# A change to a kernel

A Trainium2 kernel in raw Bass. Each change is traced through the code before it is run; then its result is given, and at the end why.

## The inputs

From the reference program:

~~~python
kernel_name = 'mk_perceiver_d2_seqx_r8_8bb12e'
~~~

The reference program's inputs, by name, type and shape:

~~~text
x: float32 [2, 128, 256]
ctx_512: float32 [2, 2048, 64]
L0_xattn_Wq: float32 [256, 256]
L0_xattn_Wkv_expand: float32 [512, 64]
L0_xattn_Wout: float32 [256, 256]
L0_attn_W_qkvz: float32 [12288, 256]
L0_attn_W_ba: float32 [64, 256]
L0_attn_conv_w: float32 [8192, 4]
L0_attn_dt_bias: float32 [32]
L0_attn_A_log: float32 [32]
L0_attn_norm_w: float32 [128]
L0_attn_W_out: float32 [256, 4096]
L0_ffn_w1: float32 [1024, 256]
L0_ffn_w2: float32 [256, 1024]
L1_xattn_Wq: float32 [2048, 256]
L1_xattn_w_kc_q: float32 [16, 128, 192]
L1_xattn_w_kc_kv: float32 [16, 128, 64]
L1_xattn_W_qr: float32 [16, 192, 64]
L1_xattn_W_kr: float32 [16, 64, 64]
L1_xattn_Wo: float32 [256, 2048]
L1_attn_W_kv_down: float32 [256, 64]
L1_attn_W_k_nope: float32 [64, 512]
L1_attn_W_k_rope: float32 [64, 256]
L1_attn_W_v: float32 [64, 512]
L1_attn_W_q_down: float32 [256, 192]
L1_attn_W_q_nope: float32 [192, 2048]
L1_attn_W_q_rope: float32 [192, 1024]
L1_attn_W_o: float32 [2048, 256]
L1_ffn_Wg: float32 [8, 256]
L1_ffn_W1: float32 [896, 256]
L1_ffn_W2: float32 [256, 896]
L1_ffn_W3: float32 [896, 256]
L1_ffn_A1: float32 [8, 32, 256]
L1_ffn_B1: float32 [8, 896, 32]
L1_ffn_A2: float32 [8, 32, 896]
L1_ffn_B2: float32 [8, 256, 32]
L1_ffn_A3: float32 [8, 32, 256]
L1_ffn_B3: float32 [8, 896, 32]
~~~

## The kernel

This version passes the check below. Parts that the changes do not touch are left out, as marked.

~~~python
from contextlib import ExitStack
import concourse.bass as bass
from concourse import mybir
F32 = mybir.dt.float32
BF16 = mybir.dt.bfloat16
U32 = mybir.dt.uint32
ALU = mybir.AluOpType
ACT = mybir.ActivationFunctionType
AX = mybir.AxisListType.X
P = 128
B = 2
D = 256
DC = D // P
TOK = B * P
CTX = 2048
LAT = 64
MASKED = -1e30
A_H, A_HD, A_PAD = 16, 16, 32
G_QK, G_V, G_HD, TAPS = 16, 32, 128, 4
RATIO = G_V // G_QK
# ... lines 21 to 23 left out
C_IN = 1024
ROUND = 12582912.0
X_H, X_K, X_CQ, X_R = 16, 128, 192, 64
XQ = X_CQ // 2
KT = CTX // P
E_H, E_KV, E_REP, E_NOPE, E_ROPE, E_V = 16, 4, 4, 128, 64, 128
# ... lines 30 to 32 left out
C_ID = 0
# ... lines 34 to 47 left out
        self.eng, self.sem, self.n, self.at, self.per = eng, sem, 0, None, 0
# ... lines 49 to 52 left out
    def enter(self, i, first, per):
        self.at, self.per, self.start = i, per, self.n
        self.n -= first * per
        self.shift = first * per
    def leave(self, turns):
        used = self.n + self.shift - self.start
        assert used == self.per, used
        self.n, self.at = self.start + self.per * turns, None
def build(nc, a, upto=6):
    ctx = ExitStack()
    def sem(name):
        return ctx.enter_context(nc.semaphore(name))
    def sb(name, shape, dt=F32):
        return ctx.enter_context(nc.sbuf_tensor(name, shape, dt))
    with ctx:
        bk = [ctx.enter_context(nc.psum_tensor(f"bank{i}", [P, 512], F32))[:] for i in range(4)]
        scores = ctx.enter_context(nc.psum_tensor("scores", [P, 4, 512], F32))
        bk += [scores[:, i, :] for i in range(4)]
        X = sb("X", [P, B, D])
# ... lines 72 to 80 left out
        ident = cst[:, C_ID:C_ID + P]
        env = dict(locals())
# ... lines 83 to 118 left out
        env.update(ln_vector=ln_vector, ln_gpsimd=ln_gpsimd, ln_tensor=ln_tensor, ln_scalar=ln_scalar, turned=turned)
        kept, bc = ctx.enter_context(ExitStack()), ctx.enter_context(ExitStack())
        def sb_kept(name, shape, dt=F32):
            return kept.enter_context(nc.sbuf_tensor(name, shape, dt))
        def sb_bc(name, shape, dt=F32):
            return bc.enter_context(nc.sbuf_tensor(name, shape, dt))
        env["w_d"] = early_d(a, sb_kept, sb_bc, sem, nc, env["pool_link"])
# ... lines 126 to 140 left out
            def _(sp):
                sp.dma_start(X[:], a["x"].rearrange("b t d -> t b d")).then_inc(s["x_in"], 16)
                sp.dma_start(cst[:, 0:C_LV], a["cst"][:, 0:C_LV]).then_inc(s["cst_in"], 16)
                sp.wait_ge(s["x_in"], 16)
                sp.wait_ge(s["cst_in"], 16)
            @block.vector
            def _(dve):
                dve.memset(ones[:], 1.0)
                dve.memset(mhalf[:], -0.5)
# ... lines 150 to 161 left out
                    def _(dve):
                        for used in env["used"]:
                            dve.sem_clear(used)
        with nc.Block() as block:
            @block.sync
            def _(sp):
                sp.dma_start(a["out"].rearrange("b t d -> t b d"), X[:]).then_inc(s["out_done"], 16)
                sp.wait_ge(s["out_done"], 16)
def stage_a(nc, a, env, own):
    X, xnT, bk, ident, cst, s = (env[k] for k in ("X", "xnT", "bk", "ident", "cst", "s"))
    link = env["dve_link"]
    def sb(name, shape, dt=F32):
        return own.enter_context(nc.sbuf_tensor("a_" + name, shape, dt))
    def sem(name):
        env["used"].append(own.enter_context(nc.semaphore("a_" + name)))
        return env["used"][-1]
    HG = A_H // 4
    ctxT = sb("ctxT", [LAT, B, P])
    wq = sb("wq", [P, DC, D])
    wkv = sb("wkv", [LAT, 2 * D])
    wo = sb("wo", [P, DC, D])
# ... lines 183 to 187 left out
    S = sb("S", [P, B, 4, 4, P])
    nmax = sb("nmax", [P, B, 4, 4])
    sums = sb("sums", [P, B, 4, 4])
# ... lines 191 to 195 left out
    sc_mm, sc_masked, nmax_done, exp_done, tr_mm, tr_cp = (sem(n) for n in "sc_mm sc_masked nmax_done exp_done tr_mm tr_cp".split())
    rec_done, pv_mm, o_cp, ot_mm, ot_cp, y_mm = (sem(n) for n in "rec_done pv_mm o_cp ot_mm ot_cp y_mm".split())
    with nc.Block() as block:
        @block.sync
        def _(sp):
            for t, d in ((ctxT, "a_ctxT"), (wq, "a_wq"), (wkv, "a_wkv"), (wo, "a_wo")):
                sp.dma_start(t[:], a[d]).then_inc(loads, 16)
            env["prefetch"](sp, "a")
        @block.gpsimd
        def _(pool):
            pool.memset(wq_pad[:], 0.0).then_inc(padded, 1)
            pool.memset(wk_pad[:], 0.0).then_inc(padded, 1)
            env["ln_gpsimd"](0)
            pool.wait_ge(padded, 2)
            pool.wait_ge(loads, 64)
            pool.tensor_copy(wk_pad[:, :, 0:A_HD], wkv[:, 0:D].rearrange("p (h e) -> p h e", h=A_H)).then_inc(padded, 1)
            for c in range(DC):
                pool.tensor_copy(wq_pad[:, c, :, 0:A_HD],
                                 wq[:, c, :].rearrange("p (h e) -> p h e", h=A_H)).then_inc(padded, 1)
        @block.tensor
        def _(pe):
# ... lines 217 to 238 left out
            for b in range(B):
                for j in range(4):
                    rows = slice(32 * j, 32 * j + 32)
# ... lines 242 to 271 left out
        def _(act):
            env["ln_scalar"](0)
            for n in range(4):
                act.wait_ge(kq_mm, n + 1)
                dst = (kT if n < 2 else qT)[:, 2 * (n % 2):2 * (n % 2) + 2, :].rearrange("p m t -> p (m t)")
                act.copy(dst, bk[1 + n]).then_inc(kq_cp, 1)
            for b in range(B):
                for j in range(4):
                    act.wait_ge(nmax_done, 4 * b + j + 1)
                    for m in range(HG):
                        last = act.activation(S[:, b, j, m, :], S[:, b, j, m, :], ACT.Exp,
                                              bias=nmax[:, b, j, m:m + 1], accum_out=sums[:, b, j, m:m + 1])
                    last.then_inc(exp_done, 1)
            act.wait_ge(ot_mm, 1)
            act.copy(oT[:].rearrange("p c t -> p (c t)"), bk[1]).then_inc(ot_cp, 1)
        @block.vector
        def _(dve):
# ... lines 289 to 314 left out
def early_b(a, sb, sem):
    w = dict(
        slab=[sb(f"b_slab{x}", [P, SLAB]) for x in range(2)], wz=[sb(f"b_wz{x}", [P, DC, 2 * P]) for x in range(2)],
        wo=[sb(f"b_wo{x}", [P, RATIO, D]) for x in range(2)], wba=sb("b_wba", [P, DC, 2 * G_V]),
        dtb=sb("b_dtb", [P, G_V]), alog=sb("b_alog", [P, G_V]), normw=sb("b_normw", [P, 1]),
        w_in=sem("b_w_in"), small_in=sem("b_small_in"), slab_in=[sem(f"b_slab_in{x}") for x in range(2)],
# ... lines 321 to 332 left out
def stage_b(nc, a, env, own):
    X, xnT, bk, ident, cst, s, mhalf, ones = (env[k] for k in ("X", "xnT", "bk", "ident", "cst", "s", "mhalf", "ones"))
    vlink, plink, alink = env["dve_link"], env["pool_link"], env["act_link"]
# ... lines 336 to 340 left out
    def sb(name, shape, dt=F32):
        return own.enter_context(nc.sbuf_tensor("b_" + name, shape, dt))
    def two(name, shape):
        return [sb(f"{name}{x}", shape) for x in range(2)]
    def sem(name):
        env["used"].append(own.enter_context(nc.semaphore("b_" + name)))
        return env["used"][-1]
    w = env["w_b"]
    slab, wz, wo, wba, dtb, alog, normw = w["slab"], w["wz"], w["wo"], w["wba"], w["dtb"], w["alog"], w["normw"]
    w_in, small_in, slab_in, wz_in, wo_in = w["w_in"], w["small_in"], w["slab_in"], w["wz_in"], w["wo_in"]
# ... lines 351 to 388 left out
    with nc.Block() as block:
        @block.sync
        def _(sp):
# ... lines 392 to 415 left out
        def _(pool):
# ... lines 417 to 437 left out
            def body(i, more):
                if more:
                    for x in range(2):
                        pool.wait_ge(y_mm, 12 * i + 2 * LAST - 1 + x)
                        pool.tensor_tensor(T[x][:], I4[:], I4[:], ALU.mult).then_inc(t_reset, 1)
                    norm(i + 1)
                else:
                    env["w_d"]["rotate_latents"]()
                for x in range(2):
                    pool.wait_ge(h_var, 2 * i + x + 1)
                    pool.tensor_tensor(hr[x][:], hv[x][:], mhalf[:, 0:4], ALU.pow).then_inc(h_pow, 1)
            loop(pool, body)
        @block.tensor
        def _(pe):
# ... lines 452 to 466 left out
            def project(i, x, chunks=range(4)):
                if 0 in chunks:
                    pe.wait_ge(slab_in[x], 16 * i + 16)
                    if x or not isinstance(i, int) or i > 0:
                        pe.wait_ge(pads_cp, 2 * i + x)
                for ch in chunks:
                    for c in range(DC):
                        last = pe.matmul(PJ[ch // 2][:, ch % 2 * TOK:(ch % 2 + 1) * TOK],
                                         slab[x][:, (c * 4 + ch) * P:(c * 4 + ch + 1) * P], xnT[:, c, :],
                                         start=(c == 0), stop=(c == DC - 1))
                if 3 in chunks:
                    last.then_inc(proj_mm, 1)
# ... lines 479 to 550 left out
            def body(i, more):
# ... lines 552 to 635 left out
        def _(act):
# ... lines 637 to 655 left out
            def squares(i):
                for x in range(2):
                    act.wait_ge(qk_mm, 2 * i + x + 1)
                    for q in range(2):
                        for b in range(B):
                            n = 2 * q + b
                            last = act.activation(yc[x][:, q, b, :], [PZ, PY][x][:, n * P:(n + 1) * P], ACT.Square,
                                                  accum_out=ssq[:, x, q, b:b + 1])
# ... lines 664 to 692 left out
            def body(i, more):
# ... lines 694 to 738 left out
        def _(dve):
# ... lines 740 to 795 left out
            def keys(i):
# ... lines 797 to 828 left out
            def body(i, more):
# ... lines 830 to 877 left out
def early_c(a, sb, sem):
    w = dict(w=[sb("c_w1", [P, DC * C_IN]), sb("c_w2", [P, C_IN // P * D])], w_in=sem("c_w_in"))
    def load(sp):
        sp.dma_start(w["w"][0][:], a["c_w1"].rearrange("p c n -> p (c n)")).then_inc(w["w_in"], 16)
        sp.dma_start(w["w"][1][:], a["c_w2"].rearrange("p c n -> p (c n)")).then_inc(w["w_in"], 16)
    w["load"] = load
    return w
def stage_c(nc, a, env, own):
    X, bk, cst, s, xn, mhalf, ones = (env[k] for k in ("X", "bk", "cst", "s", "xn", "mhalf", "ones"))
    link, alink, plink = env["dve_link"], env["act_link"], env["pool_link"]
    FC = C_IN // P
    def sb(name, shape, dt=F32):
        return own.enter_context(nc.sbuf_tensor("c_" + name, shape, dt))
    def sem(name):
        env["used"].append(own.enter_context(nc.semaphore("c_" + name)))
        return env["used"][-1]
    w, w_in = env["w_c"]["w"], env["w_c"]["w_in"]
# ... lines 895 to 898 left out
    H, xs, xr = sb("H", [P, B, C_IN]), sb("xs", [P, B, C_IN]), sb("xr", [P, B, C_IN])
# ... lines 900 to 902 left out
    wsum_done, tot_mm, wq_done, sq_done, ss_done, rn_done = (sem(n) for n in "wsum_done tot_mm wq_done sq_done ss_done rn_done".split())
    xq_done, tr_mm, tr_cp, h_mm, h_done, f_done, y_mm, idb = (sem(n) for n in "xq_done tr_mm tr_cp h_mm h_done f_done y_mm idb".split())
    TOT = [bk[1][:, 0:1], bk[7][:, 0:1]]
    with nc.Block() as block:
        @block.gpsimd
        def _(pool):
            env["ln_gpsimd"](2)
            pool.wait_ge(ss_done, 1)
            pool.tensor_tensor(rn[:, 0, :], ssg[:, 0, :], mhalf[:, 0:B], ALU.pow).then_inc(rn_done, 1)
            for b in range(B):
                pool.wait_ge(ss_done, b + 2)
                pool.tensor_tensor(rn[:, 1, b:b + 1], ssg[:, 1, b:b + 1], mhalf[:, 0:1], ALU.pow).then_inc(rn_done, 1)
        @block.scalar
        def _(act):
            act.wait_ge(w_in, 32)
            act.activation(wr[0][:], w[0][:], ACT.Abs, accum_out=wsum[:, 0:1]).then_inc(wsum_done, 1)
            act.wait_ge(s["ln_xn"], B * 3)
            for b in range(B):
                act.activation(xs[:, b, 0:D], xn[:, b, :], ACT.Square, accum_out=ss[:, 0, b:b + 1]).then_inc(sq_done, 1)
            act.activation(wr[1][:], w[1][:], ACT.Abs, accum_out=wsum[:, 1:2]).then_inc(wsum_done, 1)
            act.wait_ge(tr_mm, 1)
            act.copy(xqT[:, 0:DC, :].rearrange("p c t -> p (c t)"), bk[0].bitcast(BF16)[:, 0:DC * TOK]).then_inc(tr_cp, 1)
            act.wait_ge(f_done, 1)
            for b in range(B):
                act.wait_ge(h_mm, b + 1)
                for n in range(2):
                    alink(act.activation(H[:, b, n * 512:(n + 1) * 512], bk[2 + 2 * b + n], ACT.Gelu, scale=f[:, 0, b:b + 1]))
                act.activation(H[:, b, :], H[:, b, :], ACT.Gelu).then_inc(h_done, 1)
                act.wait_ge(h_done, b + 1)
                act.activation(xs[:, b, :], H[:, b, :], ACT.Square, accum_out=ss[:, 1, b:b + 1]).then_inc(sq_done, 1)
            for n in range(2):
                act.wait_ge(tr_mm, 2 + n)
                act.copy(xqT[:, 4 * n:4 * n + 4, :].rearrange("p c t -> p (c t)"), bk[n].bitcast(BF16)).then_inc(tr_cp, 1)
        @block.tensor
        def _(pe):
# ... lines 938 to 946 left out
            last.then_inc(tr_mm, 1)
# ... lines 948 to 956 left out
            for n in range(2):
# ... lines 958 to 961 left out
                last.then_inc(tr_mm, 1)
# ... lines 963 to 968 left out
            last.then_inc(y_mm, 1)
        @block.vector
        def _(dve):
            dve.tensor_copy(identb[:], cst[:, C_ID:C_ID + P]).then_inc(idb, 1)
            env["ln_vector"](2)
            def quantise(k, src, n, first, end, turn):
                bs = slice(first, end)
                dve.wait_ge(sq_done, B * k + end)
                dve.tensor_scalar(ssg[:, k, bs], ss[:, k, bs], 1e-24, None, ALU.max).then_inc(ss_done, 1)
                dve.wait_ge(rn_done, turn)
                for b in range(first, end):
                    link(dve.tensor_scalar(xs[:, b, 0:n], src[:, b, :], rn[:, k, b:b + 1], float(n) ** 0.5, ALU.mult, ALU.mult))
                link(dve.tensor_reduce(am[:, k, bs], xs[:, bs, 0:n], AX, ALU.max, apply_absolute_value=True))
                link(dve.tensor_scalar(am[:, k, bs], am[:, k, bs], 1e-5, None, ALU.max))
                link(dve.reciprocal(sc[:, k, bs], am[:, k, bs]))
                link(dve.tensor_scalar(sc[:, k, bs], sc[:, k, bs], 127.0, None, ALU.mult))
                for b in range(first, end):
                    link(dve.tensor_scalar(xr[:, b, 0:n], xs[:, b, 0:n], sc[:, k, b:b + 1], ROUND, ALU.mult, ALU.add))
                    link(dve.tensor_scalar(xr[:, b, 0:n], xr[:, b, 0:n], -ROUND, 127.0, ALU.add, ALU.min))
                    dve.tensor_scalar(xq[:, b, 0:n], xr[:, b, 0:n], -128.0, None, ALU.max).then_inc(xq_done, 1)
            def product_scale(k):
                dve.tensor_scalar(f[:, k, :], am[:, k, :], wmean[:, k:k + 1], 1.0 / 127.0, ALU.mult, ALU.mult).then_inc(f_done, 1)
            def quantise_weights(k):
                dve.wait_ge(tot_mm, k + 1)
                link(dve.tensor_scalar(wmean[:, k:k + 1], TOT[k], 1.0 / (C_IN * D), 1e-5, ALU.mult, ALU.max))
                link(dve.reciprocal(wscale[:, k:k + 1], wmean[:, k:k + 1]))
                link(dve.tensor_scalar(wr[k][:], w[k][:], wscale[:, k:k + 1], ROUND, ALU.mult, ALU.add))
                link(dve.tensor_scalar(wr[k][:], wr[k][:], -ROUND, 1.0, ALU.add, ALU.min))
                dve.tensor_scalar(wq[k][:], wr[k][:], -1.0, None, ALU.max).then_inc(wq_done, 1)
            quantise_weights(0)
            quantise(0, xn, D, 0, B, 1)
            product_scale(0)
            quantise_weights(1)
            for b in range(B):
                quantise(1, H, C_IN, b, b + 1, b + 2)
            product_scale(1)
            dve.wait_ge(f_done, 2)
            dve.wait_ge(y_mm, 1)
            for b in range(B):
# ... lines 1008 to 1014 stand in the diff
    def load(sp):
        sp.dma_start(w["raw"][:], a["d_ctx"]).then_inc(w["raw_in"], 16)
        sp.dma_start(w["rope"][:], a["rope"]).then_inc(w["rope_in"], 16)
        for x in range(2):
            sp.dma_start(w["w128"][x][:], a["d_w128"][x]).then_inc(w["w_in"][x], 16)
            sp.dma_start(w["w64"][x][:], a["d_w64"][x]).then_inc(w["w_in"][x], 16)
    def rotate_latents():
        HL = LAT // 2
        cos, sin = (w["rope"][:, k].unsqueeze(2).to_broadcast([P, KT, B, LAT]) for k in range(2))
        nc.gpsimd.wait_ge(w["raw_in"], 16)
        nc.gpsimd.wait_ge(w["rope_in"], 16)
# ... lines 1026 to 1040 stand in the diff
        return [sb(f"{name}{x}", shape, dt) for x in range(2)]
    def sem(name):
# ... lines 1043 to 1106 stand in the diff
                    last = pe.matmul(FB[0:XQ, TOK + half * P:TOK + (half + 1) * P].rearrange("p (b d) -> p b d", b=B),
# ... lines 1108 to 1268 stand in the diff
                dve.tensor_tensor(r1[:], q, cq, ALU.mult)
                for half in range(2):
# ... lines 1271 to 1358 stand in the diff
        wkvd=sb("e_wkvd", [P, DC, LAT]), wqd=sb("e_wqd", [P, DC, E_QR]),
        wkn=sb("e_wkn", [LAT, E_KV * E_NOPE]), wv=sb("e_wv", [LAT, E_KV * E_V]),
        wkr=sb("e_wkr", [LAT, E_KV, 2, 2, E_ROPE]),
        wqn=sb("e_wqn", [QH, 2, E_H * E_NOPE]),
        wqr=sb("e_wqr", [QH, 2, 2, E_H, E_ROPE]),
        wo=sb("e_wo", [P, E_H, D]), w_in=sem("e_w_in"), loads=5 + 2 * 3 + 2 * 3 + 1)
    def load(sp):
        for t, d in ((w["wkvd"], "e_wkvd"), (w["wqd"], "e_wqd"), (w["wkn"], "e_wkn"), (w["wv"], "e_wv"), (w["wqn"], "e_wqn")):
            sp.dma_start(t[:], a[d]).then_inc(w["w_in"], 16)
        kr = a["e_wkr"].rearrange("l (n e) -> l n e", n=E_KV)
        for twice in range(2):
            sp.dma_start(w["wkr"][:, :, 0, twice, :], kr).then_inc(w["w_in"], 16)
            for half in range(2):
                sp.dma_start(w["wkr"][:, :, 1, twice, half * RH:(half + 1) * RH], kr[:, :, (1 - half) * RH:(2 - half) * RH]).then_inc(w["w_in"], 16)
        for c in range(2):
            qr = a["e_wqr"][:, c, :].rearrange("p (h e) -> p h e", h=E_H)
            sp.dma_start(w["wqr"][:, c, 0], qr).then_inc(w["w_in"], 16)
            for half in range(2):
                sp.dma_start(w["wqr"][:, c, 1, :, half * RH:(half + 1) * RH], qr[:, :, (1 - half) * RH:(2 - half) * RH]).then_inc(w["w_in"], 16)
        sp.dma_start(w["wo"][:], a["e_wo"]).then_inc(w["w_in"], 16)
    w["load"] = load
    return w
def stage_e(nc, a, env, own):
    X, xnT, bk, ident, cst, s = (env[k] for k in ("X", "xnT", "bk", "ident", "cst", "s"))
    link = env["dve_link"]
    QH, RH = E_QR // 2, E_ROPE // 2
    NP = E_REP // 2
    def sb(name, shape, dt=F32):
        return own.enter_context(nc.sbuf_tensor("e_" + name, shape, dt))
    def two(name, shape):
        return [sb(f"{name}{x}", shape) for x in range(2)]
    def sem(name):
        env["used"].append(own.enter_context(nc.semaphore("e_" + name)))
        return env["used"][-1]
    w = env["w_e"]
    wkvd, wqd, wkn, wv, wkr, wqn, wqr, wo, w_in = w["wkvd"], w["wqd"], w["wkn"], w["wv"], w["wkr"], w["wqn"], w["wqr"], w["wo"], w["w_in"]
    kvcT, qcT = sb("kvcT", [LAT, TOK]), sb("qcT", [QH, 2, TOK])
    v = sb("v", [P, B, E_KV * E_V])
    knT = two("knT", [P, TOK])
    krT = [two(f"krT{x}", [P, TOK]) for x in range(2)]
    qnT, qrT = two("qnT", [P, E_REP, TOK]), two("qrT", [P, NP, TOK])
    r1, r2 = sb("r1", [P, TOK]), sb("r2", [P, TOK])
    S, PT, oT = (two(n, [P, E_REP, P]) for n in ("S", "PT", "oT"))
    nmax, sums, rec = (two(n, [P, E_REP]) for n in ("nmax", "sums", "rec"))
    (kz, c_mm, c_cp, v_mm, v_cp, kn_mm, kr_mm, qn_mm, qr_mm, kn_cp, kr_cp, qn_cp, qr_cp, sc_mm, masked, nmax_done, exp_done,
     rec_done, norm_done, tr_mm, tr_cp, pv_mm, pv_cp, y_mm, x_acc) = (sem(n) for n in (
         "kz c_mm c_cp v_mm v_cp kn_mm kr_mm qn_mm qr_mm kn_cp kr_cp qn_cp qr_cp sc_mm masked nmax_done exp_done "
         "rec_done norm_done tr_mm tr_cp pv_mm pv_cp y_mm x_acc").split())
    KN, KR, QN, QR, SC = bk[0], bk[1], [bk[2], bk[3]], [bk[4], bk[5]], [bk[6], bk[7]]
    scale = (E_NOPE + E_ROPE) ** -0.5
    with nc.Block() as block:
        @block.sync
        def _(sp):
            env["prefetch"](sp, "e")
        @block.gpsimd
        def _(pool):
            env["ln_gpsimd"](4)
            for x in range(2):
                for hh in range(2):
                    pool.memset(krT[hh][x][:], 0.0).then_inc(kz, 1)
        @block.tensor
        def _(pe):
            env["ln_tensor"](4)
            pe.wait_ge(w_in, 16 * w["loads"])
            pe.wait_ge(s["ln_xT"], env["turned"](4))
            for c in range(DC):
                pe.matmul(KN[0:LAT, 0:TOK], wkvd[:, c, :], xnT[:, c, :], start=(c == 0), stop=(c == DC - 1))
            for half in range(2):
                for c in range(DC):
                    last = pe.matmul(KR[0:QH, half * TOK:(half + 1) * TOK], wqd[:, c, half * QH:(half + 1) * QH], xnT[:, c, :],
# ... lines 1429 to 1433 left out
            def project(n):
# ... lines 1435 to 1443 left out
                for k in range(NP):
                    if n:
                        pe.wait_ge(qn_cp, NP * (n - 1) + k + 1)
                    for hh in range(2):
# ... lines 1448 to 1463 left out
            for n in range(E_KV):
# ... lines 1465 to 1470 left out
                for b in range(B):
                    if n:
                        pe.wait_ge(pv_cp, B * (n - 1) + b + 1)
                    tok = slice(b * P, (b + 1) * P)
# ... lines 1475 to 1478 left out
                    last.then_inc(sc_mm, 1)
                if n + 1 < E_KV:
                    project(n + 1)
                for b in range(B):
# ... lines 1483 to 1485 left out
                    last.then_inc(tr_mm, 1)
                for b in range(B):
                    pe.wait_ge(tr_cp, B * n + b + 1)
                    pe.matmul(SC[b], v[:, b, n * E_V:(n + 1) * E_V], PT[b][:].rearrange("p j q -> p (j q)"),
                              start=True, stop=True).then_inc(pv_mm, 1)
# ... lines 1491 to 1496 left out
                last.then_inc(y_mm, 1)
        @block.scalar
        def _(act):
            env["ln_scalar"](4)
            act.wait_ge(c_mm, 1)
            act.copy(kvcT[:], KN[0:LAT, 0:TOK]).then_inc(c_cp, 1)
# ... lines 1503 to 1516 left out
            for n in range(E_KV):
                for b in range(B):
                    act.wait_ge(nmax_done, B * n + b + 1)
                    for j in range(E_REP):
                        last = act.activation(S[b][:, j, :], S[b][:, j, :], ACT.Exp, bias=nmax[b][:, j:j + 1],
                                              accum_out=sums[b][:, j:j + 1])
# ... lines 1523 to 1531 left out
        def _(dve):
# ... lines 1533 to 1596 left out
def stage_f(nc, a, env, own):
    X, xnT, bk, ident, cst, s = (env[k] for k in ("X", "xnT", "bk", "ident", "cst", "s"))
    link = env["dve_link"]
# ... lines 1600 to 1602 left out
    def sb(name, shape, dt=F32):
        return own.enter_context(nc.sbuf_tensor("f_" + name, shape, dt))
    def sem(name):
        env["used"].append(own.enter_context(nc.semaphore("f_" + name)))
        return env["used"][-1]
    w = env["w_f"]
    wg, w1, w3, a1, a3, b1, b3, w2, a2, b2, w_in = w["wg"], w["w1"], w["w3"], w["a1"], w["a3"], w["b1"], w["b3"], w["w2"], w["a2"], w["b2"], w["w_in"]
    nm, sums, rs = sb("nm", [P, B]), sb("sums", [P, B]), sb("rs", [P, B])
# ... lines 1611 to 1621 left out
     rw_done, rw_mm, rw_cp, x2_done, x2s_done, a2_mm, a2_done, ams_done, y_mm) = (sem(n) for n in (
         "lg_mm nm_done ex_done mk_done mt_mm mt_cp a_mm am_done base_mm base_cp x1_mm x3_mm h1_done h3_done g_done gated "
         "rw_done rw_mm rw_cp x2_done x2s_done a2_mm a2_done ams_done y_mm").split())
# ... lines 1625 to 1627 left out
    with nc.Block() as block:
        @block.gpsimd
        def _(pool):
            env["ln_gpsimd"](5)
        @block.tensor
        def _(pe):
# ... lines 1634 to 1695 left out
        def _(act):
            env["ln_scalar"](5)
            act.wait_ge(nm_done, 1)
            for b in range(B):
                last = act.activation(pr[0][:, b, :], bk[0][:, b * M_E:(b + 1) * M_E], ACT.Exp, bias=nm[:, b:b + 1],
                                      accum_out=sums[:, b:b + 1])
# ... lines 1702 to 1716 left out
        def _(dve):
# ... lines 1718 to 1784 left out
    for half in range(2):
# ... lines 1786 to 1859 left out
~~~

## The check

Each version is built for the chip and then run in the instruction-level simulator with its race detector on. The run must end, and the outputs must be finite and agree with the reference within bounds. A version can fail by a data race, a semaphore race, a deadlock, NaN or inf, wrong values, a read of memory that it has not written, or a refusal by the build. The simulator fills memory that was never written with NaN and refuses most reads of bytes that still belong to an earlier tile.

## Change 1, to the kernel above

~~~diff
--- before.py
+++ after.py
@@ -1008,7 +1008,7 @@
                 link(dve.scalar_tensor_tensor(X[:, b, :], bk[6][:, b * D:(b + 1) * D], f[:, 1, b:b + 1], X[:, b, :], ALU.mult, ALU.add))
 def early_d(a, sb, sb_bc, sem, nc, link):
     w = dict(
-        KV=sb("d_KV", [P, KT, B, 2, LAT]), w128=[sb(f"d_w128{x}", [P, DC * X_K + X_CQ]) for x in range(2)],
+        KV=sb("d_KV", [P, B, KT // 2, 2, LAT]), w128=[sb(f"d_w128{x}", [P, DC * X_K + X_CQ]) for x in range(2)],
         w64=[sb(f"d_w64{x}", [X_R, X_CQ + LAT]) for x in range(2)], raw=sb_bc("d_raw", [P, KT, B, LAT]),
         swapped=sb_bc("d_swapped", [P, KT, B, LAT]), rope=sb_bc("d_rope", [P, 2, KT, LAT]),
         raw_in=sem("d_raw_in"), rope_in=sem("d_rope_in"), kv_done=sem("d_kv_done"), w_in=[sem(f"d_w_in{x}") for x in range(2)])
@@ -1026,15 +1026,19 @@
         nc.gpsimd.tensor_tensor(w["swapped"][:, :, :, 0:HL], w["raw"][:, :, :, HL:LAT], sin[:, :, :, 0:HL], ALU.mult)
         link(nc.gpsimd.tensor_tensor(w["swapped"][:, :, :, HL:LAT], w["raw"][:, :, :, 0:HL], sin[:, :, :, HL:LAT], ALU.mult))
         link(nc.gpsimd.tensor_tensor(w["raw"][:], w["raw"][:], cos, ALU.mult))
-        twice = [w[name][:].rearrange("p t b d -> p (t b) d").unsqueeze(2).to_broadcast([P, KT * B, 2, LAT]) for name in ("raw", "swapped")]
-        nc.gpsimd.tensor_tensor(w["KV"][:].rearrange("p t b h d -> p (t b) h d"), *twice, ALU.add).then_inc(w["kv_done"], 1)
+        for half in range(2):
+            t = slice(half * KT // 2, (half + 1) * KT // 2)
+            nc.gpsimd.tensor_tensor(w["KV"][:, :, :, half, :].rearrange("p b t d -> p t b d"), w["raw"][:, t], w["swapped"][:, t],
+                                    ALU.add).then_inc(w["kv_done"], 1)
     w.update(load=load, rotate_latents=rotate_latents)
     return w
 def stage_d(nc, a, env, own):
     X, xnT, bk, ident, cst, s, scores = (env[k] for k in ("X", "xnT", "bk", "ident", "cst", "s", "scores"))
-    link, alink = env["dve_link"], env["act_link"]
-    HP = X_H // 2
+    link = env["dve_link"]
+    UNITS = X_H * B
     KG = KT // 4
+    HT = KT // 2
+    FOLDS = X_H // 2
     def sb(name, shape, dt=F32):
         return own.enter_context(nc.sbuf_tensor("d_" + name, shape, dt))
     def two(name, shape, dt=F32):
@@ -1043,64 +1047,53 @@
         env["used"].append(own.enter_context(nc.semaphore("d_" + name)))
         return env["used"][-1]
     KV, w128, w64, w_in = env["w_d"]["KV"], env["w_d"]["w128"], env["w_d"]["w64"], env["w_d"]["w_in"]
-    KHM = two("KHM", [P, CTX], BF16)
-    KLH = two("KLH", [P, CTX], BF16)
-    kh, km, kr = two("kh", [P, 512], BF16), two("km", [P, 512], BF16), two("kr", [P, 512])
+    KM = two("KM", [P, CTX // 2])
     qh, wc = sb("qh", [P, TOK]), sb("wc", [XQ, 2, P])
     r1, r2, qr = sb("r1", [XQ, 2, TOK]), sb("r2", [XQ, 2, TOK]), sb("qr", [XQ, 2, TOK])
-    QHH, QMM, QHL = two("QHH", [P, TOK], BF16), two("QMM", [P, TOK], BF16), two("QHL", [P, TOK], BF16)
-    qres = sb("qres", [P, TOK])
+    Q = two("Q", [P, TOK])
     Pr = two("Pr", [P, CTX])
     Pt = [sb(f"Pt{g}", [P, 4, P]) for g in range(KG)]
     nm2, negm, sums, rc = sb("nm2", [P, B, 2]), sb("negm", [P, B]), sb("sums", [P, B]), sb("rc", [P, B])
-    ctxc = sb("ctxc", [P, B, X_H * LAT])
-    wkv, wo = sb("wkv", [X_K, X_H, LAT]), sb("wo", [P, X_H, D])
-    ccT, wlo = two("ccT", [P, TOK]), sb("wlo", [P, HP, D])
-    tail_in = sem("tail_in")
-    (kvt_mm, kh_done, kr_done, k_high, km_done, k_done, qh_done, f1_mm, f1_cp, f2_mm, rope_done, f3_mm, q_done, sc_mm, max_done, exp_done, rc_done, tr_mm,
-     tr_act, tr_dve, pv_mm, ev_done) = (sem(n) for n in (
-         "kvt_mm kh_done kr_done k_high km_done k_done qh_done f1_mm f1_cp f2_mm rope_done f3_mm q_done sc_mm max_done exp_done rc_done tr_mm "
-         "tr_act tr_dve pv_mm ev_done").split())
-    KB = [bk[0], bk[1], bk[2]]
+    recb, ctxT = sb("recb", [P, TOK]), sb("ctxT", [P, X_H, TOK])
+    wkv, wo, wlo = sb("wkv", [X_K, X_H, 2, LAT]), sb("wo", [P, X_H, D]), sb("wlo", [P, X_H, D])
+    (tail_in, kt_mm, kt_act, kt_dve, f1_mm, f1_cp, f2_mm, rope_done, f3_mm, q_done, low_mm, high_mm, max_done, exp_done, rc_done,
+     tr_mm, tr_act, tr_dve, pv_mm, rb_cp, ev_done, w_mm, w_cp, y_mm) = (sem(n) for n in (
+         "tail_in kt_mm kt_act kt_dve f1_mm f1_cp f2_mm rope_done f3_mm q_done low_mm high_mm max_done exp_done rc_done "
+         "tr_mm tr_act tr_dve pv_mm rb_cp ev_done w_mm w_cp y_mm").split())
+    KB = [bk[0], bk[1], bk[2], bk[4]]
     TP, CT, FB = [bk[0], bk[1]], bk[2], bk[3]
-    def pairs(eng, body):
-        body(0, True, False)
-        with eng.Fori(1, HP - 1) as p:
-            body(p, False, False)
-        body(HP - 1, False, True)
+    def y_at(n):
+        return {UNITS - 2: range(0, 6), UNITS - 1: range(6, 10)}.get(n, ())
     with nc.Block() as block:
         @block.sync
         def _(sp):
             sp.dma_start(wo[:], a["d_wo"]).then_inc(tail_in, 16)
-            sp.dma_start(wkv[:], a["d_wkv"]).then_inc(tail_in, 16)
+            for half in range(2):
+                sp.dma_start(wkv[:, :, half, :], a["d_wkv"]).then_inc(tail_in, 16)
             env["prefetch"](sp, "d")
-            with sp.Fori(0, HP - 1) as p:
-                for x in range(2):
-                    sp.wait_ge(f2_mm, 2 * p + x + 1)
-                    sp.dma_start(w128[x][:], a["d_w128"][bass.ds(2 * p + 2 + x, 1)].rearrange("h p n -> (h p) n")).then_inc(w_in[x], 16)
-                    sp.dma_start(w64[x][:], a["d_w64"][bass.ds(2 * p + 2 + x, 1)].rearrange("h p n -> (h p) n")).then_inc(w_in[x], 16)
+            for h in range(2, X_H):
+                sp.wait_ge(f2_mm, h - 1)
+                sp.dma_start(w128[h % 2][:], a["d_w128"][h]).then_inc(w_in[h % 2], 16)
+                sp.dma_start(w64[h % 2][:], a["d_w64"][h]).then_inc(w_in[h % 2], 16)
         @block.gpsimd
         def _(pool):
             env["ln_gpsimd"](3)
         @block.tensor
         def _(pe):
-            def turn_keys(k):
-                if k >= 3:
-                    pe.wait_ge(kr_done, k - 2)
-                    pe.wait_ge(kh_done, k - 2)
+            pe.wait_ge(env["w_d"]["kv_done"], 2)
+            for k in range(4):
                 for j in range(4):
-                    last = pe.transpose(KB[k % 3][:, j * P:(j + 1) * P],
-                                        KV[:, 4 * (k % 4) + j, k // 4].rearrange("p h d -> p (h d)"), ident)
-                last.then_inc(kvt_mm, 1)
-            pe.wait_ge(env["w_d"]["kv_done"], 1)
-            for k in range(3):
-                turn_keys(k)
+                    last = pe.transpose(KB[k][:, j * P:(j + 1) * P], KV[:, k // 2, 4 * (k % 2) + j].rearrange("p h d -> p (h d)"), ident)
+                last.then_inc(kt_mm, 1)
             env["ln_tensor"](3)
             pe.wait_ge(s["ln_xT"], env["turned"](3))
-            def front1(p, x):
-                h = 2 * p + x
-                pe.wait_ge(w_in[x], 32 * p + 32)
-                pe.wait_ge(q_done, h)
+            def front1(h):
+                x = h % 2
+                pe.wait_ge(w_in[x], 32 * (h // 2) + 32)
+                if h:
+                    pe.wait_ge(q_done, h)
+                if h >= 2:
+                    pe.wait_ge(w_cp, min(h - 1, FOLDS))
                 for c in range(DC):
                     pe.matmul(FB[:, 0:TOK], w128[x][:, c * X_K:(c + 1) * X_K], xnT[:, c, :], start=(c == 0), stop=(c == DC - 1))
                 for half in range(2):
@@ -1108,161 +1101,150 @@
                                      w64[x][:, half * XQ:(half + 1) * XQ],
                                      w64[x][:, X_CQ:].unsqueeze(1).to_broadcast([X_R, B, LAT]), start=True, stop=True)
                 last.then_inc(f1_mm, 1)
-            def front2(p, x):
-                pe.wait_ge(f1_cp, 2 * p + x + 1)
+            def front2(h):
+                x = h % 2
+                pe.wait_ge(f1_cp, h + 1)
                 for half in range(2):
                     last = pe.matmul(FB[0:XQ, half * TOK:(half + 1) * TOK], w128[x][:, DC * X_K + half * XQ:DC * X_K + (half + 1) * XQ],
                                      qh[:], start=True, stop=True)
                 last.then_inc(f2_mm, 1)
-            def front3(p, x):
-                pe.wait_ge(rope_done, 2 * p + x + 1)
+            def front3(h):
+                pe.wait_ge(rope_done, h + 1)
                 for half in range(2):
                     last = pe.matmul(FB[:, 0:TOK], wc[:, half, :], qr[:, half, :], start=(half == 0), stop=(half == 1))
                 last.then_inc(f3_mm, 1)
-            def turn(m, b, g):
+            def fold(k):
+                if k == 0:
+                    pe.wait_ge(tail_in, 48)
+                pe.wait_ge(q_done, k + 2)
+                for hh in range(2):
+                    h = 2 * k + hh
+                    last = pe.matmul(FB[:, hh * D:(hh + 1) * D], wkv[:, h].rearrange("p t d -> p (t d)"), wo[:, h, :], start=True, stop=True)
+                last.then_inc(w_mm, 1)
+            def score(n):
+                h, b = n // 2, n % 2
+                pe.wait_ge(q_done, h + 1)
+                if n:
+                    pe.wait_ge(exp_done, n)
+                else:
+                    pe.wait_ge(kt_act, 2)
+                    pe.wait_ge(kt_dve, 2)
+                tok = slice(b * P, (b + 1) * P)
+                for k in range(2):
+                    keys = slice(k * 512, (k + 1) * 512)
+                    for rows, half, done in ((slice(0, LAT), 0, low_mm), (slice(LAT, P), 1, high_mm)):
+                        pe.matmul(scores[:, 2 * k + half, :], Q[h % 2][rows, tok], KM[b][rows, keys], start=True, stop=True).then_inc(done, 1)
+            def turn(m, g):
                 if g >= 2:
                     pe.wait_ge(tr_act, 2 * m + g - 1)
-                elif not (isinstance(m, int) and m == 0):
+                elif m:
                     pe.wait_ge(tr_dve, 2 * m + g - 1)
                 for j in range(4):
-                    at = (4 * g + j) * P
-                    last = pe.transpose(TP[g % 2][:, j * P:(j + 1) * P], Pr[b][:, at:at + P], ident)
+                    last = pe.transpose(TP[g % 2][:, j * P:(j + 1) * P], Pr[m % 2][:, (4 * g + j) * P:(4 * g + j + 1) * P], ident)
                 last.then_inc(tr_mm, 1)
-            def weigh(m, b):
-                pe.wait_ge(ev_done, m)
-                for g in range(KG):
-                    pe.wait_ge(tr_act if g < 2 else tr_dve, 2 * m + g % 2 + 1)
+            def weigh(m):
+                h, b = m // 2, m % 2
+                if b == 0 and h:
+                    pe.wait_ge(ev_done, h)
+                q = slice(b * P, (b + 1) * P)
+                for k in range(2):
+                    pe.wait_ge((tr_act, tr_dve)[k], 2 * m + 2)
                     for j in range(4):
-                        t = 4 * g + j
-                        last = pe.matmul(CT[:, 0:LAT], Pt[g][:, j, :], KV[:, t, b, 0, :], start=(t == 0), stop=(t == KT - 1))
-                last.then_inc(pv_mm, 1)
-            front1(0, 0)
-            turn_keys(3)
-            front2(0, 0)
-            turn_keys(4)
-            front3(0, 0)
-            turn_keys(5)
-            def body(p, first, last_pair):
-                for x in range(2):
-                    for b in range(B):
-                        n = 4 * p + 2 * x + b
-                        nxt = (p, 1) if x == 0 else (p + 1, 0)
-                        more = not (last_pair and x == 1)
-                        pe.wait_ge(q_done, 2 * p + x + 1)
-                        pe.wait_ge(exp_done, n)
-                        before = not (first and x == 0 and b == 0)
-                        if first and x == 0 and b == 1:
-                            pe.wait_ge(kr_done, 2 * KG)
-                        if before:
-                            turn(n - 1, 1 - b, 0)
-                            turn(n - 1, 1 - b, 1)
-                        if first and x == 0:
-                            pe.wait_ge(k_done, KG * (b + 1))
-                        tok = slice(b * P, (b + 1) * P)
-                        for g in range(KG):
-                            keys = slice(g * 512, (g + 1) * 512)
-                            pe.matmul(scores[:, g, :], QHH[x][:, tok], KHM[b][:, keys], start=True, stop=False)
-                            pe.matmul(scores[:, g, :], QMM[x][:, tok], KHM[b][:, keys], start=False, stop=False)
-                            pe.matmul(scores[:, g, :], QHL[x][:, tok], KLH[b][:, keys], start=False, stop=True).then_inc(sc_mm, 1)
-                        if first and x == 0 and b == 0:
-                            turn_keys(6)
-                            turn_keys(7)
-                        if before:
-                            turn(n - 1, 1 - b, 2)
-                            turn(n - 1, 1 - b, 3)
-                        if more and b == 0:
-                            front1(*nxt)
-                        if more and b == 1:
-                            front3(*nxt)
-                        if before:
-                            weigh(n - 1, 1 - b)
-                        if more and b == 0:
-                            front2(*nxt)
-            pairs(pe, body)
-            pe.wait_ge(exp_done, 4 * HP)
+                        for half in range(2):
+                            pe.matmul(CT[half * LAT:(half + 1) * LAT, q], KV[:, b, 4 * k + j, half, :], Pt[2 * k + half][:, j, :],
+                                      start=(k + j == 0), stop=(k == 1 and j == 3))
+                pe.wait_ge(rc_done, m + 1)
+                last = pe.matmul(CT[:, TOK + b * P:TOK + (b + 1) * P], rc[:, b:b + 1].to_broadcast([P, P]), ident, start=True, stop=True)
+                if b == 1:
+                    last.then_inc(pv_mm, 1)
+            def project(h):
+                if h == 0:
+                    pe.wait_ge(q_done, X_H)
+                    pe.wait_ge(w_cp, FOLDS)
+                pe.wait_ge(ev_done, h + 1)
+                for b in range(B):
+                    last = pe.matmul(FB[:, b * D:(b + 1) * D], ctxT[:, h, b * P:(b + 1) * P], wlo[:, h, :],
+                                     start=(h == 0), stop=(h == X_H - 1), skip_group_check=True)
+                if h == X_H - 1:
+                    last.then_inc(y_mm, 1)
+            front1(0)
+            front2(0)
+            front3(0)
+            for n in range(UNITS):
+                h, b = n // 2, n % 2
+                more = h + 1 < X_H
+                if n:
+                    turn(n - 1, 0)
+                    turn(n - 1, 1)
+                score(n)
+                if n:
+                    turn(n - 1, 2)
+                    turn(n - 1, 3)
+                if more:
+                    (front3 if b else front1)(h + 1)
+                for k in y_at(n):
+                    project(k)
+                if n:
+                    weigh(n - 1)
+                if more and b == 0:
+                    front2(h + 1)
+                if b and h < FOLDS:
+                    fold(h)
+            for k in range(10, X_H - 1):
+                project(k)
+            pe.wait_ge(exp_done, UNITS)
             for g in range(KG):
-                turn(4 * HP - 1, 1, g)
-            weigh(4 * HP - 1, 1)
+                turn(UNITS - 1, g)
+            weigh(UNITS - 1)
+            project(X_H - 1)
         @block.scalar
         def _(act):
-            def split_keys(k):
-                b, keys, bank = k // 4, slice(k % 4 * 512, (k % 4 + 1) * 512), KB[k % 3]
-                act.wait_ge(kvt_mm, k + 1)
-                if k >= 2:
-                    act.wait_ge(kr_done, k - 1)
-                act.copy(kh[k % 2][:], bank).then_inc(kh_done, 1)
-                act.wait_ge(kh_done, k + 1)
-                act.copy(KHM[b][0:LAT, keys], kh[k % 2][0:LAT, :])
-                act.copy(KLH[b][LAT:P, keys], kh[k % 2][LAT:P, :]).then_inc(k_high, 1)
-            split_keys(0)
-            split_keys(1)
-            split_keys(2)
+            for k in range(2):
+                act.wait_ge(kt_mm, 2 * k + 1)
+                act.copy(KM[k][:, 0:512], KB[2 * k]).then_inc(kt_act, 1)
             env["ln_scalar"](3)
-            def front1(p, x):
-                act.wait_ge(f1_mm, 2 * p + x + 1)
+            def front1(h):
+                act.wait_ge(f1_mm, h + 1)
                 act.copy(qh[:], FB[:, 0:TOK])
                 act.copy(wc[:].rearrange("p f d -> p (f d)"), FB[0:XQ, TOK:2 * TOK]).then_inc(f1_cp, 1)
-            def front3(p, x):
-                act.wait_ge(f3_mm, 2 * p + x + 1)
-                act.copy(QHL[x][0:LAT, :], FB[0:LAT, 0:TOK])
-                act.copy(QHH[x][:], FB[:, 0:TOK]).then_inc(qh_done, 1)
-            def keep(m, h, b):
-                act.wait_ge(rc_done, m + 1)
-                act.wait_ge(pv_mm, m + 1)
-                at = slice(h * LAT, (h + 1) * LAT) if isinstance(h, int) else bass.ds(h * LAT, LAT)
-                act.activation(ctxc[:, b, at], CT[:, 0:LAT], ACT.Copy, scale=rc[:, b:b + 1]).then_inc(ev_done, 1)
+            def front3(h):
+                act.wait_ge(f3_mm, h + 1)
+                act.copy(Q[h % 2][:], FB[:, 0:TOK]).then_inc(q_done, 1)
+            def fold(k):
+                act.wait_ge(w_mm, k + 1)
+                act.copy(wlo[:, 2 * k:2 * k + 2, :].rearrange("p h n -> p (h n)"), FB).then_inc(w_cp, 1)
+            def spread(h):
+                act.wait_ge(pv_mm, h + 1)
+                act.copy(recb[:], CT[:, TOK:2 * TOK]).then_inc(rb_cp, 1)
             def turn(m):
                 for g in range(2):
                     act.wait_ge(tr_mm, 4 * m + g + 1)
                     act.copy(Pt[g][:].rearrange("p j q -> p (j q)"), TP[g]).then_inc(tr_act, 1)
-            front1(0, 0)
-            split_keys(3)
-            front3(0, 0)
-            split_keys(4)
-            split_keys(5)
-            def body(p, first, last_pair):
-                for x in range(2):
-                    for b in range(B):
-                        n = 4 * p + 2 * x + b
-                        nxt = (p, 1) if x == 0 else (p + 1, 0)
-                        more = not (last_pair and x == 1)
-                        if not (first and x == 0 and b == 0):
-                            turn(n - 1)
-                        if first and x == 0 and b == 0:
-                            split_keys(6)
-                            split_keys(7)
-                        if more:
-                            (front1 if b == 0 else front3)(*nxt)
-                        act.wait_ge(max_done, n + 1)
-                        act.activation(Pr[b][:], scores[:].rearrange("p g k -> p (g k)"), ACT.Exp, bias=negm[:, b:b + 1],
-                                       accum_out=sums[:, b:b + 1]).then_inc(exp_done, 1)
-                        if not (first and x == 0 and b == 0):
-                            keep(n - 1, 2 * p + x - (b == 0), 1 - b)
-            pairs(act, body)
-            turn(4 * HP - 1)
-            keep(4 * HP - 1, X_H - 1, 1)
+            front1(0)
+            front3(0)
+            for n in range(UNITS):
+                h, b = n // 2, n % 2
+                if n:
+                    turn(n - 1)
+                if b == 0 and 1 <= h <= FOLDS:
+                    fold(h - 1)
+                if h + 1 < X_H:
+                    (front3 if b else front1)(h + 1)
+                act.wait_ge(max_done, n + 1)
+                act.activation(Pr[b][:], scores[:].rearrange("p g k -> p (g k)"), ACT.Exp, bias=negm[:, b:b + 1],
+                               accum_out=sums[:, b:b + 1]).then_inc(exp_done, 1)
+                if b == 0 and h:
+                    spread(h - 1)
+            turn(UNITS - 1)
+            spread(X_H - 1)
         @block.vector
         def _(dve):
+            for k in range(2):
+                dve.wait_ge(kt_mm, 2 * k + 2)
+                dve.tensor_copy(KM[k][:, 512:1024], KB[2 * k + 1]).then_inc(kt_dve, 1)
             env["ln_vector"](3)
-            def split_keys(k):
-                b, keys, kx = k // 4, slice(k % 4 * 512, (k % 4 + 1) * 512), k % 2
-                dve.wait_ge(kh_done, k + 1)
-                dve.tensor_tensor(kr[kx][:], KB[k % 3], kh[kx][:], ALU.subtract).then_inc(kr_done, 1)
-                dve.wait_ge(kr_done, k + 1)
-                dve.tensor_copy(KHM[b][LAT:P, keys], kr[kx][LAT:P, :])
-                dve.tensor_copy(km[kx][0:LAT, :], kr[kx][0:LAT, :]).then_inc(km_done, 1)
-                dve.wait_ge(km_done, k + 1)
-                dve.wait_ge(k_high, k + 1)
-                dve.tensor_tensor(KLH[b][0:LAT, keys], kr[kx][0:LAT, :], km[kx][0:LAT, :], ALU.subtract).then_inc(k_done, 1)
-            def split_queries(p, x):
-                dve.wait_ge(qh_done, 2 * p + x + 1)
-                link(dve.tensor_tensor(qres[:], FB[:, 0:TOK], QHH[x][:], ALU.subtract))
-                link(dve.tensor_copy(QMM[x][:], qres[:]))
-                dve.tensor_tensor(QHL[x][LAT:P, :], qres[LAT:P, :], QMM[x][LAT:P, :], ALU.subtract).then_inc(q_done, 1)
-            for k in range(4):
-                split_keys(k)
-            def rotate(p, x):
-                dve.wait_ge(f2_mm, 2 * p + x + 1)
+            def rotate(h):
+                dve.wait_ge(f2_mm, h + 1)
                 q = FB[0:XQ].rearrange("p (f t) -> p f t", f=2)
                 cq = cst[0:XQ, C_CQ:C_CQ + 2 * TOK].rearrange("p (f t) -> p f t", f=2)
                 sq = cst[0:XQ, C_SQ:C_SQ + 2 * TOK].rearrange("p (f t) -> p f t", f=2)
@@ -1271,88 +1253,40 @@
                     last = dve.tensor_tensor(r2[:, half, :], q[:, 1 - half, :], sq[:, half, :], ALU.mult)
                 link(last)
                 dve.tensor_tensor(qr[:], r1[:], r2[:], ALU.add).then_inc(rope_done, 1)
+            def reciprocal(m):
+                dve.wait_ge(exp_done, m + 1)
+                dve.reciprocal(rc[:, m % 2:m % 2 + 1], sums[:, m % 2:m % 2 + 1]).then_inc(rc_done, 1)
             def turn(m):
                 for g in range(2, KG):
                     dve.wait_ge(tr_mm, 4 * m + g + 1)
                     dve.tensor_copy(Pt[g][:].rearrange("p j q -> p (j q)"), TP[g % 2]).then_inc(tr_dve, 1)
-            rotate(0, 0)
-            split_keys(4)
-            split_queries(0, 0)
-            split_keys(5)
-            def body(p, first, last_pair):
-                for x in range(2):
-                    for b in range(B):
-                        n = 4 * p + 2 * x + b
-                        nxt = (p, 1) if x == 0 else (p + 1, 0)
-                        more = not (last_pair and x == 1)
-                        if b == 1 and more:
-                            rotate(*nxt)
-                        for k in range(2):
-                            dve.wait_ge(sc_mm, 4 * n + 2 * k + 2)
-                            last = dve.tensor_reduce(nm2[:, b, k:k + 1], scores[:, 2 * k:2 * k + 2, :].rearrange("p g k -> p (g k)"),
-                                                     AX, ALU.max, negate=True)
-                        link(last)
-                        dve.tensor_tensor(negm[:, b:b + 1], nm2[:, b, 0:1], nm2[:, b, 1:2], ALU.min).then_inc(max_done, 1)
-                        if not (first and x == 0 and b == 0):
-                            dve.wait_ge(exp_done, n)
-                            dve.reciprocal(rc[:, 1 - b:2 - b], sums[:, 1 - b:2 - b]).then_inc(rc_done, 1)
-                            turn(n - 1)
-                        if first and x == 0 and b == 0:
-                            split_keys(6)
-                            split_keys(7)
-                        if b == 1 and more:
-                            split_queries(*nxt)
-            body(0, True, False)
-            per = 10
-            with dve.Fori(1, HP - 1) as p:
-                link.enter(p, 1, per)
-                body(p, False, False)
-                link.leave(HP - 2)
-            body(HP - 1, False, True)
-            dve.wait_ge(exp_done, 4 * HP)
-            dve.reciprocal(rc[:, 1:2], sums[:, 1:2]).then_inc(rc_done, 1)
-            turn(4 * HP - 1)
-    ct_mm, ct_cp, w_mm, w_cp, y_mm = (sem(n) for n in "ct_mm ct_cp w_mm w_cp y_mm".split())
-    with nc.Block() as block:
-        @block.tensor
-        def _(pe):
-            pe.wait_ge(tail_in, 32)
-            for q in range(HP + 1):
-                if q < HP:
-                    if q >= 2:
-                        pe.wait_ge(ct_cp, q - 1)
-                    for b in range(B):
-                        last = pe.transpose(bk[q % 2][:, b * P:(b + 1) * P], ctxc[:, b, q * P:(q + 1) * P], ident)
-                    last.then_inc(ct_mm, 1)
-                    if q >= 2:
-                        pe.wait_ge(w_cp, q - 1)
-                    for hh in range(2):
-                        last = pe.matmul(bk[2 + q % 2][hh * LAT:(hh + 1) * LAT, 0:D], wkv[:, 2 * q + hh, :], wo[:, 2 * q + hh, :],
-                                         start=True, stop=True)
-                    last.then_inc(w_mm, 1)
-                if q >= 1:
-                    k = q - 1
-                    pe.wait_ge(ct_cp, k + 1)
-                    pe.wait_ge(w_cp, k + 1)
-                    for b in range(B):
-                        last = pe.matmul(bk[4 + b][:, 0:D], ccT[k % 2][:, b * P:(b + 1) * P], wlo[:, k, :],
-                                         start=(k == 0), stop=(k == HP - 1))
-                    last.then_inc(y_mm, 1)
-        @block.scalar
-        def _(act):
-            for k in range(HP):
-                act.wait_ge(w_mm, k + 1)
-                act.copy(wlo[:, k, :], bk[2 + k % 2][:, 0:D]).then_inc(w_cp, 1)
-        @block.vector
-        def _(dve):
-            for k in range(HP):
-                dve.wait_ge(ct_mm, k + 1)
-                if k >= 2:
-                    dve.wait_ge(y_mm, k - 1)
-                dve.tensor_copy(ccT[k % 2][:], bk[k % 2][:, 0:TOK]).then_inc(ct_cp, 1)
-            dve.wait_ge(y_mm, HP)
-            for b in range(B):
-                link(dve.tensor_tensor(X[:, b, :], X[:, b, :], bk[4 + b][:, 0:D], ALU.add))
+            def normalise(h):
+                dve.wait_ge(rb_cp, h + 1)
+                dve.tensor_tensor(ctxT[:, h, :], CT[:, 0:TOK], recb[:], ALU.mult).then_inc(ev_done, 1)
+            rotate(0)
+            for n in range(UNITS):
+                h, b = n // 2, n % 2
+                if b and h + 1 < X_H:
+                    rotate(h + 1)
+                if n:
+                    reciprocal(n - 1)
+                for k in range(2):
+                    dve.wait_ge(low_mm, 2 * n + k + 1)
+                    dve.wait_ge(high_mm, 2 * n + k + 1)
+                    last = dve.tensor_reduce(nm2[:, b, k:k + 1], scores[:, 2 * k:2 * k + 2, :].rearrange("p g k -> p (g k)"),
+                                             AX, ALU.max, negate=True)
+                link(last)
+                dve.tensor_tensor(negm[:, b:b + 1], nm2[:, b, 0:1], nm2[:, b, 1:2], ALU.min).then_inc(max_done, 1)
+                if n:
+                    turn(n - 1)
+                if b == 0 and h:
+                    normalise(h - 1)
+            reciprocal(UNITS - 1)
+            turn(UNITS - 1)
+            normalise(X_H - 1)
+            dve.wait_ge(y_mm, 1)
+            xs = X[:].rearrange("p b d -> p (b d)")
+            link(dve.tensor_tensor(xs, xs, FB, ALU.add))
 def early_e(a, sb, sem):
     QH, RH = E_QR // 2, E_ROPE // 2
     w = dict(
~~~

### Trace

1. The diff, in order.
- `early_d`: `KV` becomes `[P, B, 8, 2, LAT]`, holding 16 key tiles as two halves of 8.
- `rotate_latents`: two adds, so `kv_done` reaches 2.
- `stage_d` buffers: the bf16 splits go. `KM`, `Q`, `recb`, `ctxT`, a doubled `wkv` and a 16-head `wlo` come in. `KB` takes `bk[4]`.
- sync: a second `wkv` DMA, so `tail_in` totals 48, and an unrolled head loop.
- tensor: `fold`, `score`, `weigh`, `project`. Banks are `TP` 0/1, `CT` 2, `FB` 3, scores 4-7.
- scalar: `KM` copies, `Q`, `fold`, `spread`.
- vector: `KM` copies, `reciprocal`, `normalise`, and one add of `FB` into `X`.
- The second Block, with its `ct_mm`/`ct_cp` chain, is removed.

2. Does `KV` hold what its readers want? With half 0, `t` is 0..8; with half 1, it is 8..16. Destination `KV[:, :, :, half, :]`, rearranged to t b d, is [P,8,2,64], and so is `w["raw"][:, t]`. The `link` on the cosine product still stands before both adds. PE waits `kv_done` for 2. Every element is written.

3. Keys. Transpose k takes `KV[:, k // 2, 4 * (k % 2) + j]`: k=0 and 1 are b=0, k=2 and 3 are b=1. Rows 0:64 carry tiles 0-7 and rows 64:128 carry tiles 8-15. ACT copies `KB[0]` and `KB[2]` into columns 0:512; DVE copies `KB[1]` and `KB[3]` into 512:1024. `kt_mm` targets are 1 and 3 for ACT, 2 and 4 for DVE, which match. Bank 4 is also scores bank 0, but `score(0)` waits `kt_act` 2 and `kt_dve` 2 first. The banks that `ln_tensor(3)` uses are in lines left out.

4. Row tiles in `score`. The low matmul reads rows 0:64 of `Q` and `KM`, and the high one rows 64:128. `Q` has q in both halves because `wc` comes from a broadcast `[X_R, B, LAT]`. Could two row tiles write one bank, which the Trainium skill's PSUM page calls a collision? Outputs are `scores[:, 2 * k + half, :]`: low takes banks 0 and 2 of the four, high 1 and 3. They are different banks, and DVE waits both `low_mm` and `high_mm` at 2n+k+1. That is sound.

5. Key order. Score bank 2k+half holds tiles 4k..4k+3 of that half. `turn` sends columns (4g+j)*P to `Pt[g]`, and `weigh` pairs `Pt[2 * k + half][:, j, :]` with `KV[:, b, 4 * k + j, half, :]`. For k=1, half=1, j=0, that is Pt[3] with tile 12, as scored.

6. Written bits in `CT`. Half 0 starts in partitions 0:64, half 1 in 64:128: different quadrants, so neither start clears the other's bits. The `rc` matmul starts only after both groups have ended, and clearing bits keeps data. For b=1, `start` clears the bits of b=0 columns, but nothing accumulates there again. The data survives until `normalise`.

7. The `rc` product: stationary `rc` broadcast to [P,P] against `ident` gives rc[q] in each row, which is right for the transposed context. Is `rc[:, b]` overwritten early? `reciprocal(m)` waits `exp_done` m+1, which follows score(m), and that follows weigh(m-2) on PE. Matmuls complete in order, so the reader has finished.

8. `CT` reuse. `spread(h)` waits `pv_mm` h+1, `normalise(h)` waits `rb_cp` h+1, and `weigh(2h+2)` waits `ev_done` h+1. ACT and DVE reads of bank 2 are serialised, and `recb` is protected by the same chain.

9. `FB` through the heads. front1(h) waits `q_done` h and, from h=2, `w_cp` min(h-1, 8). fold(0) comes after unit 1 and waits `q_done` 2, given by front3(1) in unit 1. ACT drains fold(0) in unit 2 before its front1(2). fold(7) comes after unit 15 with `q_done` 9, and ACT drains it in unit 16. Head 15's front3 is in unit 29, and project(0) waits `q_done` 16 and `w_cp` 8. The bank is free then.

10. Cycles? First trip: PE score(0), then front1(1) and front2(1); DVE reduces; ACT's front1(1) precedes exp(0). Middle trip n=10: turn(9,0..1), score(10) on `exp_done` 10, turns 2 and 3 on `tr_act` 19 and 20; ACT's `turn(9)` is first in its unit. In weigh(9), `tr_dve` 20 follows max(10), whose score is already issued. Last: project(15) waits `ev_done` 16, reached by spread(15) and normalise(15) after weigh(31). No wait is circular. `tail_in` 48 equals one `wo` and two `wkv` loads. `w_in` for h=2 wants 64: two early loads plus two later ones.

11. Space: `KV` falls from 16384 to 8192 bytes. New stage buffers total 8192+2048+1024+16384+8192+16384+16384 = 68608 against the old 67584. The net need is smaller.

12. `project`, the accumulation over 16 heads. Both b write bank 3, all four quadrants: `FB[:, b * D:(b + 1) * D]` is columns 0:256 for b=0 and 256:512 for b=1. The flag is `start=(h == 0)` for each b. Are two groups open in one bank × quadrant?
- project(0), b=0: start clears the bank's bits, writes columns 0:256 and sets their bits.
- project(0), b=1: start clears the bits of the whole 2 KiB bank, columns 0:256 included, then writes 256:512 and sets only those.
- project(1), b=0: `start=False` finds columns 0:256 clear and overwrites. Head 0's product for batch 0 is gone.
- project(1), b=1: bits set, so it accumulates properly.
- project(2) onward: both sets are set, both add.

The skill's PSUM page states exactly this: a second `first_mm` clears the first group's bits, and the next matmul without it overwrites, with no error. `skip_group_check=True` asks the check for such overlap to stand aside.

13. Does anything restore head 0? The folded weight is right: `wkv` doubled over t gives `wlo` in both row halves, so each head's two key halves are summed once. The final add takes `FB` as it stands into `X`. Batch 0 therefore gets heads 1-15 only. The removed Block had put each batch in its own bank, `bk[4 + b]`, so it lacked this overlap. The missing term is one of sixteen head outputs for every token of batch 0, and the error then passes through stages E and F. It is finite and not a rounding-size loss.

14. Weighing. Orders on scores, `CT`, `FB`, `Pt` and `rc` close on printed waits, and no cycle or unwritten read appears. The lost head is certain on every schedule, since PE writes land in issue order. The remaining doubts are the banks of `ln_tensor` and whether the tolerance could hide one head. The forecast is finite output that disagrees with the reference.

Verdict before the run: it gives wrong values (chance of passing: 5 in 100).

### Result

The version failed with a data race.

~~~text
RaceCondition: Single-core race (core 0)
READ(d_Pr0) without proper synchronization with prior op WRITE(d_Pr0) which is Activation instruction #516, but this READ is only synchronized with Activation instructions through #515.
Prior Instruction I-4931 : ACT Activation wait:S[d_max_done]>=1 out=[dt.float32@d_Pr0_set:[[2048, 128], [1, 2048]], dt.float32@d_sums_set:[[2, 128], [1, 1]]] in=[dt.float32@scores_set:[[2048, 128], [1, 2048]], dt.float32@d_negm_set:[[2, 128], [1, 1]], 1, 0] func=ActivationFunctionType.Exp  update:S[d_exp_done]++1
Current Instruction I-3174 :  PE Matmult out=[dt.float32@bank0_set:[[512, 128], [1, 128]]] in=[dt.float32@cst_set:[[3848, 128], [1, 128]], dt.float32@d_Pr0_set:[[2048, 128], [1, 128]]] start_tensor_calc=True stop_tensor_calc=True is_transpose=True tile_size=(128, 128) tile_position=(0, 0) 
~~~

## Trying a fix

The message names PE transpose I-3174, writing bank0 and reading d_Pr0, against ACT's exp I-4931 (#516), which waits d_max_done 1: unit 0. PE is ordered only after ACT #515. At n=1, PE runs `turn(0, 0)` and `turn(0, 1)` before `score(1)`, yet `pe.wait_ge(exp_done, n)` stands inside `score`. With m=0, neither branch of `turn` waits. For later m, `tr_dve` covers the earlier turn, not exp m. The change moved this wait behind the first two turns. A repair needs `exp_done` n before `turn(n - 1, 0)`; the final turns have their wait. Separately, step 12's slip in `project` stays: b=1's start at h=0 clears b=0's bits in `FB`. Starting only at b=0 clears the bank once, so b=1 then overwrites.

~~~diff
--- before.py
+++ after.py
@@ -1165,5 +1165,5 @@
                 for b in range(B):
                     last = pe.matmul(FB[:, b * D:(b + 1) * D], ctxT[:, h, b * P:(b + 1) * P], wlo[:, h, :],
-                                     start=(h == 0), stop=(h == X_H - 1), skip_group_check=True)
+                                     start=(h == 0 and b == 0), stop=(h == X_H - 1), skip_group_check=True)
                 if h == X_H - 1:
                     last.then_inc(y_mm, 1)
@@ -1175,4 +1175,5 @@
                 more = h + 1 < X_H
                 if n:
+                    pe.wait_ge(exp_done, n)
                     turn(n - 1, 0)
                     turn(n - 1, 1)
~~~

Exp n-1 depends on score(n-1) and on PE work issued in earlier units, so the earlier wait closes no cycle, and turns 2 and 3 follow it. In `project`, both column halves now survive head 0: one clear, then each half overwrites once and adds fifteen times. No space or count changes. Left are a second race hidden behind this one and the interleaved row-half groups in `CT`; the printed waits for `Pt`, `rc` and `FB` recount soundly. Chance of passing: 83 in 100.

The patched version passed the check.

The pass confirms that the early `exp_done` wait closes the race and that no other one shows. It cures the fault and gives up only the overlap of the first two turns with the Exp they read, which was never safe. The wait left in `score` is now redundant. The `start` line was not run alone, so neither its need nor its effect is proven, and the patched version was not run on a chip.

## Why change 1 failed

The deciding rule is that a PE read of `Pr` must be ordered after the ACT write of the same unit, by a wait that PE issues before the read. The skill's overview gives it: engines run in parallel and synchronise only through semaphores. Before the change, `pe.wait_ge(exp_done, n)` stood ahead of all four turns. On a chip (not run), PE could transpose unwritten or stale probabilities.

The trace in hindsight. Step 10 missed the fault. It wrote "turn(9,0..1), score(10) on `exp_done` 10" in exactly the issue order that exposes the fault, but asked only whether waits could form a cycle. It did not ask what orders the read of `Pr[m % 2]` after its Exp, and its first trip stopped before `turn(0, 0)`. Step 14 then listed orders on scores, `CT`, `FB`, `Pt` and `rc` as closed; `Pr` is missing, and no step visited it. Its statement that no unwritten read appears is false: nothing ordered `turn(0, 0)` after the first write of `d_Pr0`. Comparing the place of `exp_done` before and after the change would have shown the loss.

Step 12 holds by the PSUM page. The failing run stopped at the race and did not report it, so the loss of head 0 was not seen in a run. The patched version does not have it, because its `start` clears the bank once. Step 14 forecast a run that ends with wrong values; the race came first, so that forecast was false.

To carry over. When a change regroups a per-unit loop into helper functions, list each cross-engine buffer a helper reads and find the wait issued before that read, on its producer or on work ordered after the producer, starting from the first trip; a wait inside a helper called later does not cover it.
